# A change to a kernel

A Trainium2 kernel in Tile for eight cores. Each change is traced through the code before it is run; then its result is given, and at the end why.

## The inputs

From the reference program:

~~~python
kernel_name = 'mk_adj_resnorm_d2_adj_r2_be95af'
~~~

The reference program's inputs, by name, type and shape, before any split over the cores:

~~~text
x: bfloat16 [64, 128, 384]
adj: bfloat16 [64, 128, 128]
L0_gnn_W_left: bfloat16 [2, 384, 384]
L0_gnn_W_right: bfloat16 [2, 384, 384]
L0_gnn_W_lin: bfloat16 [2, 384, 384]
L0_gnn_b_lin: bfloat16 [2, 384]
L0_gnn_ln_a: bfloat16 [2, 384]
L0_gnn_ln_b: bfloat16 [2, 384]
L1_gnn_Wq: bfloat16 [384, 384]
L1_gnn_Wk: bfloat16 [384, 384]
L1_gnn_Wv: bfloat16 [384, 384]
L1_gnn_bv: bfloat16 [384]
L1_gnn_Wo: bfloat16 [384, 384]
L1_gnn_bo: bfloat16 [384]
~~~

## The kernel

This version passes the check below. Parts that the changes do not touch are left out, as marked.

~~~python
import math
from contextlib import ExitStack
from concourse import mybir
import concourse.tile as tile
from concourse.libnrt import PhysicalAddress, get_dma_mask_from_physical, logical_to_physical_core_id
BF = mybir.dt.bfloat16
F32 = mybir.dt.float32
AF = mybir.ActivationFunctionType
OP = mybir.AluOpType
CORES = ("core_a", "core_b", "hbm")
H = 384
NB = 8
SIZES = (1,) * 8
NS = len(SIZES)
SAFE = (1e-24, 1e24)
SAFE_ADJ = 20.0
FIRST = [sum(SIZES[:s]) for s in range(NS)]
WHERE = [(s, b) for s in range(NS) for b in range(SIZES[s])]
TEMPER_INV = float(1.0 / (384.0 ** 0.5))
SCALE = float(384.0 ** -0.5)
BESSEL = float((384.0 / 383.0) ** 0.5)
ROOT = float(384.0 ** -0.5)
LOGK = -22.0
KS = float(math.exp(LOGK))
LAT = {"ALL": 0.0, "PE": 197.0, "ACT": 155.0, "DVE": 135.0, "POOL": 85.0, "SP": 1300.0, "DMA": 0.0}
STAGGER = 2000.0
TURN_Z = (4, 5, 6, 7)
TURN_X = (0, 1, 2, 3, 4)
BANKS = {"b": 8}
BIAS = {"DVE": 100.0, "POOL": -200.0}
def input_shard_spec():
    return {"x": (CORES, None, None), "adj": (CORES, None, None)}
class Task:
    __slots__ = ("eng", "fn", "deps", "acq", "rel", "s", "succ", "cp", "ndep", "ready", "idx")
    def __init__(self, eng, fn, deps, acq, rel, s, ready, idx):
        self.eng, self.fn, self.acq, self.rel, self.s, self.ready, self.idx = eng, fn, acq, rel, s, ready, idx
        self.deps = [d for d in deps if d is not None]
        self.succ, self.cp, self.ndep = [], 0.0, len(self.deps)
        for d in self.deps:
            d.succ.append(self)
class Plan:
    def __init__(self):
        self.tasks = []
        self.busy = {}
    def add(self, eng, fn, deps=(), acq=None, rel=None, s=0, ready=0.0):
        t = Task(eng if isinstance(eng, dict) else dict([eng]), fn, deps, acq, rel, s, ready, len(self.tasks))
        self.tasks.append(t)
        return t
    def run(self):
        for t in reversed(self.tasks):
# ... lines 51 to 54 left out
        left = len(self.tasks)
# ... lines 56 to 91 left out
        return max(v for k, v in free.items() if k != "SP")
def mm(n, k=1):
    return k * (0.515 * n + 3.0)
def act(n, ptr=0, sb=False):
    return 0.833 * n + (92.0 if sb else 50.0) + 93.0 * ptr
def dve(n, x=1.0):
    return 1.04 * n / x + 65.0
def kernel(tc: tile.TileContext, ins: dict, outs: list) -> None:
    nc = tc.nc
    out = outs[0]
    V, S, G, PE = nc.vector, nc.scalar, nc.gpsimd, nc.tensor
    plan = Plan()
    add = plan.add
    with ExitStack() as es:
        cst = es.enter_context(tc.sbuf_pool(name="cst", bufs=1))
        big = es.enter_context(tc.sbuf_pool(name="big", bufs=1))
        wk = es.enter_context(tc.sbuf_pool(name="wk", bufs=4))
        sm = es.enter_context(tc.sbuf_pool(name="sm", bufs=8))
        ps = es.enter_context(tc.psum_pool(name="ps", bufs=8))
        def bank(shape, dt=F32):
            return ps.tile(shape, dt, name="bk", tag="b", bufs=8)
        x_sb = cst.tile([128, NB, H], BF, name="x_sb")
        adj_sb = cst.tile([128, NB, 128], BF, name="adj_sb")
        w = {}
        at = {}
        xin = ins["x"].rearrange("b p f -> p b f")
        ain = ins["adj"].rearrange("b p f -> p b f")
        queue = {"sp": 80.0, "act": 80.0, "pool": 2600.0, "gen": 0.0, "dma": 0.0, "done": []}
        def arrive(key, busy, eng=None, turn=False):
            done = queue["done"]
            if eng is nc.gpsimd:
# ... lines 123 to 136 left out
        def span(s):
            return slice(FIRST[s], FIRST[s] + SIZES[s])
        def after(key, b0, b1):
            for b in range(b0, b1):
                at["%s%d" % (key, b)] = at[key]
        def load_w(key, src, eng):
            w[key] = cst.tile([128, 3, H], BF, name="w_" + key)
            eng.dma_start(out=w[key][:], in_=src.rearrange("(c p) h -> p c h", p=128))
            arrive(key, 880, eng)
        def load_bc(key, src, eng):
            w[key] = cst.tile([128, H], BF, name="w_" + key)
            eng.dma_start(out=w[key][:], in_=src.rearrange("(o f) -> o f", o=1).broadcast_to([128, H]))
            arrive(key, 273, eng)
        def load_col(key, dst, src, eng):
            eng.dma_start(out=dst, in_=src.rearrange("(c p) -> p c", p=128), allow_slow_non_contiguous=True)
            arrive(key, 168, eng)
        def load_x(b0, b1):
            nc.sync.dma_start(out=x_sb[:, b0:b1], in_=xin[:, b0:b1])
            arrive("x", 290 * (b1 - b0))
            after("x", b0, b1)
        def per_stream(name, shape):
            return [big.tile(shape(SIZES[s]), BF, name="%s%d" % (name, s)) for s in range(NS)]
        hl = per_stream("hl", lambda g: [128, g, H + 1])
        vv = per_stream("vv", lambda g: [128, g, 12, 33])
        hT = per_stream("hT", lambda g: [128, 3, g * 128])
        gT = per_stream("gT", lambda g: [128, 3, 2, g * 128])
        qk = per_stream("qk", lambda g: [128, 3, 2, g * 128])
        xT = cst.tile([128, 3, NB * 128], BF, name="xT")
        adjT = cst.tile([128, NB, 128], BF, name="adjT")
        M2 = cst.tile([128, NB, 2, 128], BF, name="M2")
        EA = cst.tile([128, NB, 128], BF, name="EA")
        x1 = per_stream("x1", lambda g: [128, g, H])
        sends = [big.tile([128, H], BF, name="sd%d" % b) for b in range(NB)]
        wT = {}
        def load_wT(key, src):
            wT[key] = cst.tile([128, 3, H], BF, name="wT_" + key)
            nc.sync.dma_start_transpose(out=wT[key][:], in_=src[:, :])
            arrive("T" + key, 1008, None, True)
        def load_xT(b0, b1, eng):
            eng.dma_start_transpose(out=xT[:, :, b0 * 128:b1 * 128], in_=ins["x"][b0:b1].rearrange("b p f -> (b p) f"))
            arrive("xT", 336 * (b1 - b0), eng, True)
            after("xT", b0, b1)
        groups_a = ((0, 4), (4, 8))
        def load_aT(g, eng):
            b0, b1 = groups_a[g]
            eng.dma_start_transpose(out=adjT[:, b0:b1].rearrange("p b n -> p (b n)"), in_=ins["adj"][b0:b1].rearrange("b p f -> (b p) f"))
            arrive("aT%d" % g, 112 * (b1 - b0), eng, True)
        def load_a(g, eng):
            b0, b1 = groups_a[g]
            eng.dma_start(out=adj_sb[:, b0:b1], in_=ain[:, b0:b1])
            arrive("adj%d" % g, 182 * (b1 - b0), eng)
        abT = cst.tile([128, 2, 3], BF, name="abT")
        bvT = cst.tile([128, 3], BF, name="bvT")
        ident = cst.tile([128, 128], BF, name="ident")
        G.memset(ident[:], 1.0)
        half = cst.tile([128, 2], F32, name="half")
        nhalf = cst.tile([128, 3], F32, name="nhalf")
        G.memset(half[:], 0.5)
        logk = cst.tile([128, 1], F32, name="logk")
        G.memset(logk[:], LOGK)
        G.memset(nhalf[:, 0:2], -0.5)
        G.memset(nhalf[:, 2:3], -1.0)
        for s in range(NS):
            G.memset(hl[s][:, :, H:H + 1], 1.0)
            G.memset(vv[s][:, :, :, 32:33], 1.0)
        heat = bank([128, 128])
        for _ in range(30):
            PE.matmul(heat[:], lhsT=ident[:], rhs=ident[:], start=True, stop=True)
        G.affine_select(out=ident[:], in_=ident[:], compare_op=OP.is_equal, fill=0.0, base=0, pattern=[[-1, 128]], channel_multiplier=1)
        load_xT(0, 1, nc.sync)
        load_w("L0", ins["L0_gnn_W_left"][0], nc.scalar)
        load_w("R0", ins["L0_gnn_W_right"][0], nc.scalar)
        load_xT(1, 3, nc.sync)
        load_a(0, nc.gpsimd)
        load_aT(0, nc.sync)
        load_wT("N0", ins["L0_gnn_W_lin"][0])
        load_bc("bl0", ins["L0_gnn_b_lin"][0], nc.gpsimd)
        load_xT(3, 8, nc.sync)
        load_a(1, nc.gpsimd)
        load_aT(1, nc.sync)
        load_col("aT", abT[:, 0], ins["L0_gnn_ln_a"][0], nc.gpsimd)
        load_col("bT", abT[:, 1], ins["L0_gnn_ln_b"][0], nc.gpsimd)
        load_w("L1", ins["L0_gnn_W_left"][1], nc.sync)
        load_w("R1", ins["L0_gnn_W_right"][1], nc.sync)
        load_wT("N1", ins["L0_gnn_W_lin"][1])
        load_bc("bl1", ins["L0_gnn_b_lin"][1], nc.sync)
        load_bc("a1", ins["L0_gnn_ln_a"][1], nc.sync)
        load_bc("b1", ins["L0_gnn_ln_b"][1], nc.sync)
        load_x(0, 2)
        load_wT("q", ins["L1_gnn_Wq"])
        load_wT("k", ins["L1_gnn_Wk"])
        load_x(2, 8)
        load_wT("v", ins["L1_gnn_Wv"])
        load_wT("o", ins["L1_gnn_Wo"])
        load_col("bv", bvT[:], ins["L1_gnn_bv"], nc.sync)
        load_bc("bo", ins["L1_gnn_bo"], nc.sync)
        load_bc("bvr", ins["L1_gnn_bv"], nc.sync)
        abF = cst.tile([128, 2, 3], F32, name="abF")
        def copy(e, o, i):
            if e == "ACT":
                S.copy(out=o, in_=i)
            elif e == "DVE":
                V.tensor_copy(out=o, in_=i)
            else:
                G.tensor_copy(out=o, in_=i)
        def shift_x(e):
            G.dma_start(out=x_sb[:], in_=ins["L0_gnn_ln_b"][1].rearrange("(o q f) -> o q f", o=1, q=1).broadcast_to([128, NB, H]), accum_op=OP.add)
        xb_t = add(("POOL", 1050), shift_x, ready=max(at["x0"], at["x7"]))
        xb_t = add(("DMA", 5000), None, [xb_t])
        ab_t = add(("DVE", 70), lambda e: V.tensor_copy(out=abF[:], in_=abT[:]), ready=at["bT"])
        nb1 = cst.tile([128, H], BF, name="nb1")
        nb1_t = add(("DVE", 170), lambda e: V.tensor_scalar(out=nb1[:], in0=w["b1"][:], scalar1=-1.0, scalar2=None, op0=OP.mult), ready=at["b1"])
        omean = cst.tile([128, 4], F32, name="omean")
        def o_mean(e):
            for c in range(3):
                junk = wk.tile([128, H], BF, name="junk", bufs=2)
                S.activation(out=junk[:], in_=wT["o"][:, c, :], func=AF.Identity, scale=1.0 / H, accum_out=omean[:, c:c + 1])
        def bo_mean(e):
            junk = wk.tile([128, H], BF, name="junk", bufs=2)
            S.activation(out=junk[:], in_=w["bo"][:], func=AF.Identity, scale=1.0 / H, accum_out=omean[:, 3:4])
        def o_center(e):
            for c in range(3):
                (V if e == "DVE" else G).tensor_scalar(out=wT["o"][:, c, :], in0=wT["o"][:, c, :], scalar1=omean[:, c:c + 1], scalar2=None, op0=OP.subtract)
# ... lines 260 to 263 left out
        rep = cst.tile([128, 3, 128], BF, name="rep")
        rep_t = add(("DVE", 470), lambda e: V.tensor_copy(out=rep[:], in_=bvT[:].rearrange("p (c o) -> p c o", o=1).broadcast_to([128, 3, 128])), ready=at["bv"])
        def bo_pe(e):
            bob["p"] = p = bank([128, H])
            for c in range(3):
                PE.matmul(p[:], lhsT=rep[:, c, :], rhs=wT["o"][:, c, :], start=(c == 0), stop=(c == 2))
        bo_p = add(("PE", mm(H, 3)), bo_pe, [rep_t, oc_t], acq=("b", 1), ready=max(at["bo"], at["To"]), s=9000.0)
        bo_t = add(("DVE", dve(H)), lambda e: V.scalar_tensor_tensor(out=w["bo"][:], in0=bob["p"][:], scalar=omean[:, 3:4], in1=w["bo"][:], op0=OP.subtract, op1=OP.add), [bo_p, bm_t], rel=("b", 1))
        def tok_transpose(s, src_fn, deps, evac, ready=0.0):
            box = {}
            def pe(e):
                box["t"] = t = bank([128, 3, SIZES[s] * 128], BF)
                for c in range(3):
                    for b in range(SIZES[s]):
                        PE.transpose(t[:, c, b * 128:(b + 1) * 128], src_fn(b, c), ident[:])
            p = add(("PE", mm(128, 3 * SIZES[s])), pe, deps, acq=("b", 1), s=FIRST[s] * STAGGER, ready=ready)
            return evac(box, p)
        masks = []
        for g, (b0, b1) in enumerate(groups_a):
            n = (b1 - b0) * 128
            bb = slice(b0, b1)
            m0 = add(("POOL", 110 + 0.95 * n), lambda e, bb=bb, b0=b0, b1=b1: G.affine_select(out=M2[:, bb, 0, :], in_=adjT[:, bb], compare_op=OP.is_ge, fill=0.0, base=0, pattern=[[0, b1 - b0], [-1, 128]], channel_multiplier=1), ready=at["aT%d" % g])
            m1 = add(("POOL", 110 + 0.95 * n), lambda e, bb=bb, b0=b0, b1=b1: G.affine_select(out=M2[:, bb, 1, :], in_=adj_sb[:, bb], compare_op=OP.is_gt, fill=0.0, base=0, pattern=[[0, b1 - b0], [1, 128]], channel_multiplier=-1), ready=at["adj%d" % g])
            ea = add(("ACT", act(n, 0, True)), lambda e, bb=bb: S.activation(out=EA[:, bb], in_=adjT[:, bb], func=AF.Exp), s=12000.0, ready=at["aT%d" % g])
            masks.append((m0, m1, ea))
        def stream(s):
            GB = SIZES[s]
            TOK = GB * 128
            bs = range(GB)
            T = lambda eng, fn, deps=(), **k: add(eng, fn, deps, s=FIRST[s] * STAGGER, **k)
            ht = []
            htr = max(at["xT%d" % b] for b in range(FIRST[s], FIRST[s] + SIZES[s]))
            mine = [masks[g] for g, (b0, b1) in enumerate(groups_a) if b0 < FIRST[s] + GB and FIRST[s] < b1]
            mt = [m for g in mine for m in g[:2]]
            ea = [g[2] for g in mine]
            tok0 = slice(FIRST[s] * 128, (FIRST[s] + GB) * 128)
            hsrc = lambda l: xT[:, :, tok0] if l == 0 else hT[s][:]
            for l in range(2):
                gt = []
                for hc in range(3):
                    box = {}
                    def g_pe(e, hc=hc, box=box, l=l):
                        box["p"] = p = bank([128, 2, TOK])
                        for side, key in enumerate(("L%d" % l, "R%d" % l)):
                            for oc in range(3):
                                PE.matmul(p[:, side], lhsT=w[key][:, oc, hc * 128:(hc + 1) * 128], rhs=hsrc(l)[:, oc, :], start=(oc == 0), stop=(oc == 2))
                    p = T(("PE", mm(TOK, 6)), g_pe, ht, acq=("b", 1), ready=max(at["R%d" % l], htr))
                    gt.append(T({"ACT": act(2 * TOK), "DVE": dve(2 * TOK)}, lambda e, hc=hc, box=box: copy(e, gT[s][:, hc], box["p"][:]), [p], rel=("b", 1)))
                hlt = []
                for b in bs:
                    box = {}
                    def h_pe(e, b=b, box=box, l=l):
                        box["p"] = p = bank([128, H])
                        for hc in range(3):
                            PE.matmul(p[:], lhsT=hsrc(l)[:, hc, b * 128:(b + 1) * 128], rhs=wT["N%d" % l][:, hc, :], start=(hc == 0), stop=(hc == 2))
                    p = T(("PE", mm(H, 3)), h_pe, ht, acq=("b", 1), ready=max(at["TN%d" % l], htr))
                    hlt.append(T(("DVE", dve(H)), lambda e, b=b, box=box, l=l: V.tensor_tensor(out=hl[s][:, b, 0:H], in0=box["p"][:], in1=w["bl%d" % l][:], op=OP.add), [p], rel=("b", 1), ready=at["bl%d" % l]))
                st = {}
                def u_pe(e, st=st, l=l):
                    st["u"] = up = bank([128, GB, 2, 128])
                    for b in bs:
                        for hc in range(3):
                            PE.matmul(up[:, b], lhsT=hsrc(l)[:, hc, b * 128:(b + 1) * 128], rhs=gT[s][:, hc, :, b * 128:(b + 1) * 128], start=(hc == 0), stop=(hc == 2))
                def prod(e, st=st):
                    st["prod"] = t = wk.tile([128, GB, 2, 128], BF, name="prod")
                    V.tensor_tensor(out=t[:], in0=st["u"][:], in1=M2[:, span(s)], op=OP.mult)
                def usum(e, st=st):
                    st["us"] = t = wk.tile([128, GB, 128], BF, name="us")
                    eng = V if e == "DVE" else G
                    eng.tensor_tensor(out=t[:], in0=st["prod"][:, :, 0, :], in1=st["prod"][:, :, 1, :], op=OP.add)
                def uexp(e, st=st):
                    st["ex"] = t = wk.tile([128, GB, 128], BF, name="ex")
                    S.activation(out=t[:], in_=st["us"][:], func=AF.Exp, scale=TEMPER_INV, bias=logk[:])
                def emul(e, st=st):
                    st["eT"] = t = wk.tile([128, GB, 128], BF, name="eT")
                    eng = V if e == "DVE" else G
                    eng.tensor_tensor(out=t[:], in0=st["ex"][:], in1=adjT[:, span(s)], op=OP.mult)
# ... lines 341 to 347 left out
                for b in bs:
                    def c_pe(e, b=b, st=st):
                        st["c"][b] = c = bank([128, H + 1])
                        PE.matmul(c[:], lhsT=st["eT"][:, b, :], rhs=hl[s][:, b, :], start=True, stop=True)
                    def c_st(e, b=b, st=st):
                        if st["mv"][0] is None:
                            st["mv"][0] = sm.tile([128, GB, 2], F32, name="mv")
                            st["den"][0] = sm.tile([128, GB], F32, name="den")
                        c = st["c"][b]
                        q = sm.tile([128, 6], F32, name="st")
                        V.bn_stats(out=q[:], in_=c[:, 0:H])
                        V.bn_aggr(out=st["mv"][0][:, b, :], in_=q[:])
                        V.tensor_scalar(out=st["den"][0][:, b:b + 1], in0=c[:, H:H + 1], scalar1=1e-10 * KS, scalar2=1e-3, op0=OP.add, op1=OP.mult)
                    p = T(("PE", mm(H)), c_pe, [et, hlt[b]], acq=("b", 1))
                    ln.append(T(("DVE", 732), c_st, [p]))
                def powr(e, st=st):
                    st["sd"] = t = sm.tile([128, GB], F32, name="sdv")
                    G.tensor_tensor(out=t[:], in0=st["mv"][0][:, :, 1], in1=half[:, 0:GB], op=OP.pow)
                def small(e, st=st):
                    rr = sm.tile([128, GB], F32, name="rr")
                    st["r"] = r = sm.tile([128, GB], F32, name="r")
                    st["nb"] = nb = sm.tile([128, GB], F32, name="nb")
                    if e == "DVE":
                        V.scalar_tensor_tensor(out=rr[:], in0=st["sd"][:], scalar=BESSEL, in1=st["den"][0][:], op0=OP.mult, op1=OP.add)
                        V.reciprocal(out=r[:], in_=rr[:])
                        V.scalar_tensor_tensor(out=nb[:], in0=st["mv"][0][:, :, 0], scalar=-1.0, in1=r[:], op0=OP.mult, op1=OP.mult)
                    else:
                        G.tensor_scalar(out=rr[:], in0=st["sd"][:], scalar1=BESSEL, scalar2=st["den"][0][:], op0=OP.mult, op1=OP.add)
                        G.tensor_tensor(out=r[:], in0=rr[:], in1=nhalf[:, 2:3], op=OP.pow)
                        G.tensor_scalar(out=nb[:], in0=st["mv"][0][:, :, 0], scalar1=r[:], scalar2=-1.0, op0=OP.mult, op1=OP.mult)
# ... lines 378 to 380 left out
                for b in bs:
                    def zf(e, b=b, st=st):
                        st["z"][b] = z = wk.tile([128, H], BF, name="z", bufs=10)
                        if e == "ACT":
                            S.activation(out=z[:], in_=st["c"][b][:, 0:H], func=AF.Identity, scale=st["r"][:, b:b + 1], bias=st["nb"][:, b:b + 1])
                        else:
                            V.tensor_scalar(out=z[:], in0=st["c"][b][:, 0:H], scalar1=st["r"][:, b:b + 1], scalar2=st["nb"][:, b:b + 1], op0=OP.mult, op1=OP.add)
                    zt.append(T({"ACT": act(H, 2), "DVE": 585}, zf, [p], rel=("b", 1)))
                if l == 0:
                    def relu(box, p):
                        r = []
                        for c in range(3):
                            r.append(T(("ACT", act(TOK, 2)), lambda e, c=c: S.activation(out=hT[s][:, c, :], in_=box["t"][:, c, :], func=AF.Relu, scale=abF[:, 0, c:c + 1], bias=abF[:, 1, c:c + 1]), [p, ab_t], rel=("b", 1) if c == 2 else None))
                        return r
                    if s in TURN_Z:
                        def turn(e, st=st):
                            nc.sync.dma_start_transpose(out=hT[s][:], in_=st["z"][0][:])
# ... lines 398 to 403 left out
            xs = [x_sb[:, FIRST[s] + b, :] for b in bs]
            f = {"mv": [None]}
            ln = []
            for b in bs:
                z = lambda b=b, st=st: st["z"][b]
                def m1f(e, z=z):
                    (V if e == "DVE" else G).tensor_tensor(out=z()[:], in0=z()[:], in1=w["a1"][:], op=OP.mult)
                def a1f(e, z=z):
                    V.tensor_tensor(out=z()[:], in0=z()[:], in1=nb1[:], op=OP.max)
                def resid(e, z=z, b=b):
                    (V if e == "DVE" else G).tensor_tensor(out=xs[b], in0=z()[:], in1=xs[b], op=OP.add)
                def stats(e, b=b):
                    if f["mv"][0] is None:
                        f["mv"][0] = sm.tile([128, GB, 2], F32, name="mvx")
                    q = sm.tile([128, 6], F32, name="st")
                    V.bn_stats(out=q[:], in_=xs[b])
                    V.bn_aggr(out=f["mv"][0][:, b, :], in_=q[:])
                p = T({"DVE": dve(H, 2), "POOL": 866}, m1f, [zt[b]], ready=at["b1"])
                p = T(("DVE", dve(H, 2)), a1f, [p, nb1_t])
                p = T({"DVE": dve(H, 2), "POOL": 866}, resid, [p, xb_t])
                ln.append(T(("DVE", 671), stats, [p]))
            def pw(e):
                f["r"] = r = sm.tile([128, GB], F32, name="rx")
                G.tensor_scalar(out=r[:], in0=f["mv"][0][:, :, 1], scalar1=1e-5, scalar2=None, op0=OP.add)
                G.tensor_tensor(out=r[:], in0=r[:], in1=nhalf[:, 0:GB], op=OP.pow)
            p = T(("POOL", 740 + 160 * GB), pw, ln)
            x1t = []
            for b in bs:
                x1t.append(T({"DVE": 290}, lambda e, b=b: (V if e == "DVE" else G).tensor_scalar(out=x1[s][:, b, :], in0=xs[b], scalar1=f["mv"][0][:, b, 0:1], scalar2=f["r"][:, b:b + 1], op0=OP.subtract, op1=OP.mult), [p]))
            trp = []
            def ev(box, p):
                trp.append(p)
                return [T({"DVE": dve(3 * TOK, 2), "ACT": act(3 * TOK)}, lambda e: copy(e, hT[s][:], box["t"][:]), [p], rel=("b", 1))]
            if s in TURN_X:
                trp.append(T(("SP", 1250), lambda e: nc.sync.dma_start_transpose(out=hT[s][:], in_=x1[s][:, 0, :]), x1t))
                ht = trp
                turned.append(trp[0])
            else:
                ht = tok_transpose(s, lambda b, c: x1[s][:, b, c * 128:(c + 1) * 128], x1t, ev)
            x1b = [T({"POOL": 866, "DVE": dve(H, 2)}, lambda e, b=b: (V if e == "DVE" else G).tensor_tensor(out=x1[s][:, b, :], in0=x1[s][:, b, :], in1=w["bo"][:], op=OP.add), [trp[0], bo_t]) for b in bs]
            qkt = []
            for c in range(3):
                box = {}
                def qk_pe(e, c=c, box=box):
                    box["p"] = p = bank([128, 2, TOK])
                    for i, key in enumerate("qk"):
                        for hc in range(3):
                            PE.matmul(p[:, i], lhsT=wT[key][:, hc, c * 128:(c + 1) * 128], rhs=hT[s][:, hc, :], start=(hc == 0), stop=(hc == 2))
                p = T(("PE", mm(TOK, 6)), qk_pe, ht, acq=("b", 1), ready=at["Tk"])
                qkt.append(T({"ACT": act(2 * TOK), "DVE": dve(2 * TOK)}, lambda e, c=c, box=box: copy(e, qk[s][:, c], box["p"][:]), [p], rel=("b", 1)))
            vt = []
            for b in bs:
                box = {}
                def v_pe(e, b=b, box=box):
                    box["p"] = p = bank([128, 12, 32])
                    for hc in range(3):
                        PE.matmul(p[:], lhsT=hT[s][:, hc, b * 128:(b + 1) * 128], rhs=wT["v"][:, hc, :], start=(hc == 0), stop=(hc == 2))
                p = T(("PE", mm(H, 3)), v_pe, ht, acq=("b", 1), ready=at["Tv"])
                vt.append(T({"ACT": act(H), "DVE": dve(H)}, lambda e, b=b, box=box: copy(e, vv[s][:, b, :, 0:32], box["p"][:]), [p], rel=("b", 1)))
            for b in bs:
                held.append(attn(s, b, qkt, vt[b], ea, x1b[b]))
        def attn(s, b, qkt, vt, ea, x1b):
            T = lambda eng, fn, deps=(), **k: add(eng, fn, deps, s=(FIRST[s] + b) * STAGGER, **k)
            tk = slice(b * 128, (b + 1) * 128)
            d = {}
            def s_pe(e):
                d["banks"] = banks = [bank([128, 3, 128]) for _ in range(4)]
                for c in range(3):
                    for j in range(4):
                        pr = slice(32 * j, 32 * j + 32)
                        PE.matmul(banks[j][:, c, :], lhsT=qk[s][pr, c, 1, tk], rhs=qk[s][pr, c, 0, tk], start=True, stop=True)
            sp = T(("PE", 305), s_pe, qkt, acq=("b", 4))
            pt = []
            for j in range(4):
                def ex(e, j=j):
                    if "P" not in d:
                        d["P"] = wk.tile([128, 4, 3, 128], BF, name="P")
                    S.activation(out=d["P"][:, j], in_=d["banks"][j][:], func=AF.Exp, scale=SCALE)
                pt.append(T(("ACT", act(H)), ex, [sp], rel=("b", 1)))
            pmt = []
            for j in (0, 2):
                def pm(e, j=j):
                    Pf = d["P"][:, j:j + 2].rearrange("p j c n -> p (j c) n")
                    V.tensor_tensor(out=Pf, in0=Pf, in1=EA[:, FIRST[s] + b, :].rearrange("p (o n) -> p o n", o=1).broadcast_to([128, 6, 128]), op=OP.mult)
                pmt.append(T(("DVE", 467), pm, pt[j:j + 2] + ea))
            def pv(e):
                d["o"] = o = bank([128, 12, 33])
                for c in range(3):
                    for j in range(4):
                        h = c * 4 + j
                        PE.matmul(o[:, h, :], lhsT=d["P"][:, j, c, :], rhs=vv[s][:, b, h, :], start=True, stop=True)
            p = T(("PE", 310), pv, pmt + [vt], acq=("b", 1))
            def nrm(e):
                rs = RS[:, FIRST[s] + b].rearrange("p (h o) -> p h o", o=1)
                V.reciprocal(out=rs, in_=d["o"][:, :, 32:33])
                d["on"] = o = wk.tile([128, 12, 32], BF, name="o")
                V.tensor_tensor(out=o[:], in0=d["o"][:, :, 0:32], in1=rs.broadcast_to([128, 12, 32]), op=OP.mult)
            p = nt = T(("DVE", 736), nrm, [p], rel=("b", 1))
            def tr(e):
                d["t"] = t = bank([128, 3, 128], BF)
                of = d["on"][:].rearrange("p h d -> p (h d)")
                for c in range(3):
                    PE.transpose(t[:, c, :], of[:, c * 128:(c + 1) * 128], ident[:])
            p = T(("PE", mm(128, 3)), tr, [p], acq=("b", 1))
            def oc(e):
                d["oT"] = o = wk.tile([128, 3, 128], BF, name="oT")
                copy(e, o[:], d["t"][:])
            p = T({"DVE": dve(H, 2), "ACT": act(H)}, oc, [p], rel=("b", 1))
            def wo(e):
                d["y"] = y = bank([128, H])
                PE.matmul(y[:], lhsT=ident[:], rhs=x1[s][:, b, :], start=True, stop=False)
            def wo2(e):
                y = d["y"]
                for c in range(3):
                    PE.matmul(y[:], lhsT=d["oT"][:, c, :], rhs=wT["o"][:, c, :], start=False, stop=(c == 2))
            q = T(("PE", mm(H)), wo, [nt, x1b], acq=("b", 1))
            p = T(("PE", mm(H, 3)), wo2, [p, q])
            def st(e):
                if e == "ACT":
                    d["var"] = v = sm.tile([128, 1], F32, name="vary")
                    junk = wk.tile([128, H], BF, name="junk", bufs=2)
                    S.activation(out=junk[:], in_=d["y"][:], func=AF.Square, scale=ROOT, accum_out=v[:])
                else:
                    mv = sm.tile([128, 2], F32, name="mvy")
                    q = sm.tile([128, 6], F32, name="st")
                    V.bn_stats(out=q[:], in_=d["y"][:])
                    V.bn_aggr(out=mv[:], in_=q[:])
                    d["var"] = mv[:, 1:2]
            p = T({"ACT": 465, "DVE": 667}, st, [p])
            def pw(e):
                d["r"] = r = sm.tile([128, 1], F32, name="ry")
                G.tensor_scalar(out=r[:], in0=d["var"][:], scalar1=1e-5, scalar2=None, op0=OP.add)
                G.tensor_tensor(out=r[:], in0=r[:], in1=nhalf[:, 0:1], op=OP.pow)
            p = T(("POOL", 790), pw, [p])
            def yf(e):
                if e == "ACT":
                    S.activation(out=sends[FIRST[s] + b][:], in_=d["y"][:], func=AF.Identity, scale=d["r"][:])
                else:
                    V.tensor_scalar(out=sends[FIRST[s] + b][:], in0=d["y"][:], scalar1=d["r"][:], scalar2=None, op0=OP.mult)
            return nt, T({"DVE": 530, "ACT": act(H, 1)}, yf, [p], rel=("b", 1))
        held = []
        turned = []
        RS = cst.tile([128, NB, 12], F32, name="RS")
        ones = cst.tile([128, 1], F32, name="ones")
        G.memset(ones[:], 1.0)
        amax = cst.tile([128, 1], F32, name="amax")
        rng = cst.tile([128, 2], F32, name="rng")
        def adj_range(e, g):
            b0, b1 = groups_a[g]
            V.tensor_reduce(out=rng[:, g:g + 1], in_=adj_sb[:, b0:b1].rearrange("p b n -> p (b n)"), axis=mybir.AxisListType.X, op=OP.max, apply_absolute_value=True)
        def adj_test(e):
            V.tensor_scalar(out=amax[:], in0=rng[:, 0:1], scalar1=rng[:, 1:2], scalar2=SAFE_ADJ, op0=OP.max, op1=OP.is_le)
        adj_r = [add(("DVE", 605), lambda e, g=g: adj_range(e, g), s=9000.0, ready=at["adj%d" % g] + 500.0) for g in range(2)]
        adj_ok = add(("DVE", 130), adj_test, adj_r, s=20000.0)
        def test(e):
            r = RS[:].rearrange("p b h -> p (b h)")
            t = sm.tile([128, 12 * NB], F32, name="ok", bufs=1)
            V.tensor_scalar(out=t[:], in0=r, scalar1=SAFE[0], scalar2=None, op0=OP.is_ge)
            V.scalar_tensor_tensor(out=t[:], in0=r, scalar=SAFE[1], in1=t[:], op0=OP.is_le, op1=OP.mult)
            V.scalar_tensor_tensor(out=t[:], in0=r, scalar=1.0 / 128.0, in1=t[:], op0=OP.not_equal, op1=OP.mult, accum_out=good[:])
        def total(e):
            fb["n"] = p = bank([1, 1])
            PE.matmul(p[:], lhsT=good[:], rhs=ones[:], start=True, stop=False)
            PE.matmul(p[:], lhsT=amax[:], rhs=ones[:], start=False, stop=True)
        def flag(e):
            V.tensor_scalar(out=bad[:], in0=fb["n"][:].broadcast_to([1, 16]), scalar1=128.0 * (12 * NB + 1) - 0.5, scalar2=None, op0=OP.is_lt)
        def tell(e):
            cc = chan["cc"]
            cc.remote_dma_broadcast_einops(bads[:], bad[:], remote_sem=cc.sems[NB], repeat="R p f -> S p R f")
            cc.wait_inc(cc.sems[NB], 16, acquire=[bads[:]])
        def worst(e):
            V.tensor_reduce(out=any_bad[:], in_=bads[:].rearrange("p r f -> p (r f)"), axis=mybir.AxisListType.X, op=OP.max)
        def guard(e):
            v = nc.values_load(any_bad[0:1, 0:1], min_val=0, max_val=1)
            fb["p"] = bank([128, 3, 128])
            fb["t"] = bank([128, 3, 128], BF)
            fb["y"] = bank([128, H])
            with tc.If(v == 1):
                for b in range(NB):
                    exact(b)
                resend()
        good = cst.tile([128, 1], F32, name="good")
        bad = cst.tile([1, 16], F32, name="bad")
        bads = cst.tile([1, 8, 16], F32, name="bads")
        any_bad = cst.tile([1, 1], mybir.dt.int32, name="any_bad")
        fb = {
            "o": cst.tile([128, 12, 32], BF, name="fb_o"),
            "a": cst.tile([128, 3, 128], F32, name="fb_a"),
            "e": cst.tile([128, 3, 128], BF, name="fb_e"),
            "x": cst.tile([128, 3, 128], BF, name="fb_x"),
            "b": cst.tile([128, 3, 32], BF, name="fb_b"),
            "s": [cst.tile([128, 3], F32, name="fb_s%d" % i) for i in range(5)],
            "mv": cst.tile([128, 2], F32, name="fb_mv"),
            "st": cst.tile([128, 6], F32, name="fb_st"),
            "r": cst.tile([128, 1], F32, name="fb_r"),
        }
        def exact(n):
            s, b = WHERE[n]
            tk = slice(b * 128, (b + 1) * 128)
            X = mybir.AxisListType.X
# ... lines 604 to 607 left out
            for j in range(4):
# ... lines 609 to 623 left out
                V.reciprocal(out=r[:], in_=sm_[:])
                V.scalar_tensor_tensor(out=mn[:], in0=pad[:], scalar=-1.0, in1=r[:], op0=OP.mult, op1=OP.mult)
                V.tensor_tensor(out=r[:], in0=r[:], in1=mn[:], op=OP.add)
                V.tensor_tensor(out=pe[:], in0=pe[:], in1=wide(r, 128), op=OP.mult)
                t = fb["t"]
                for c in range(3):
                    PE.transpose(t[:, c, :], pe[:, c, :], ident[:])
                et = fb["x"]
                S.copy(out=et[:], in_=t[:])
                q = fb["y"][:, 0:96].rearrange("p (c d) -> p c d", d=32)
                for c in range(3):
                    PE.matmul(q[:, c], lhsT=et[:, c, :], rhs=vv[s][:, b, c * 4 + j, 0:32], start=True, stop=True)
                pb = fb["b"]
                V.tensor_tensor(out=pb[:], in0=bvv[:, :, j, :], in1=wide(pad, 32), op=OP.mult)
                V.tensor_tensor(out=ov[:, :, j, :], in0=q, in1=pb[:], op=OP.subtract)
            project(n, o)
        def project(n, o):
            s, b = WHERE[n]
            t = fb["t"]
            of = o[:].rearrange("p h d -> p (h d)")
            for c in range(3):
                PE.transpose(t[:, c, :], of[:, c * 128:(c + 1) * 128], ident[:])
            oT = fb["x"]
            S.copy(out=oT[:], in_=t[:])
            y = fb["y"]
            PE.matmul(y[:], lhsT=ident[:], rhs=x1[s][:, b, :], start=True, stop=False)
            for c in range(3):
                PE.matmul(y[:], lhsT=oT[:, c, :], rhs=wT["o"][:, c, :], start=False, stop=(c == 2))
            mv = fb["mv"]
            q = fb["st"]
            V.bn_stats(out=q[:], in_=y[:])
            V.bn_aggr(out=mv[:], in_=q[:])
            r = fb["r"]
            G.tensor_scalar(out=r[:], in0=mv[:, 1:2], scalar1=1e-5, scalar2=None, op0=OP.add)
            G.tensor_tensor(out=r[:], in0=r[:], in1=nhalf[:, 0:1], op=OP.pow)
            V.tensor_scalar(out=sends[n][:], in0=y[:], scalar1=mv[:, 0:1], scalar2=r[:], op0=OP.subtract, op1=OP.mult)
        groups = [list(range(8))]
        o4 = out.rearrange("(r b) p f -> p r b f", r=8)
        rvs = [big.tile([128, 8, H], BF, name="rv%d" % b) for b in range(NB)]
        chan = {}
        again = nc.dram_tensor("again", [8, NB, 128, H], BF)
        def meet():
            chan["cc"] = chan["late"].enter_context(tc.collective(replica_groups=groups, shared_outs=[t[:] for t in rvs] + [bads[:], again[:]], sems=NB + 3))
        def route(arm):
            rank = arm.logical % 8
            phys = lambda r: logical_to_physical_core_id(arm.logical - rank + r, arm.node_id_4, trn_type="TRN2")
            if rank:
                pa = PhysicalAddress.from_phys(phys(0), node_id=arm.node_id_4)
                return rank, dict(pid=pa.pnc, routing_id=pa.rid, dma_engine_mask=get_dma_mask_from_physical(arm.pa.phys, phys(0)))
            return 0, sum(bin(get_dma_mask_from_physical(phys(r), arm.pa.phys)).count("1") for r in range(1, 8))
        def send(b):
            rv, mine = rvs[b], sends[b]
            cc = chan["cc"]
            parts = [(cc.sems[b], slice(0, 128))] if b < NB - 1 else [(cc.sems[b], slice(0, 64)), (cc.sems[NB + 2], slice(64, 128))]
            for arm in tc.SwitchCoreId([mybir.EngineType.Pool, mybir.EngineType.SP], n=128):
                rank, way = route(arm)
                if rank:
                    for sem, pr in parts:
                        cc.remote_dma(rv[pr, rank], mine[pr], remote_sem=sem, **way)
                else:
                    cc.wait_entry_barrier(synchronizes=[rv[:]])
                    nc.sync.dma_start(out=o4[:, 0, b, :], in_=mine[:])
                    for sem, pr in parts:
                        cc.wait_inc(sem, way, acquire=[rv[pr]])
                    for sem, pr in parts:
                        if len(parts) == 1:
                            nc.sync.dma_start(out=o4[:, 1:4, b, :], in_=rv[:, 1:4])
                            nc.sync.dma_start(out=o4[:, 4:8, b, :], in_=rv[:, 4:8])
                        else:
                            nc.sync.dma_start(out=o4[pr, 1:8, b, :], in_=rv[pr, 1:8])
        def resend():
            cc, sem = chan["cc"], chan["cc"].sems[NB + 1]
            for arm in tc.SwitchCoreId([mybir.EngineType.Pool, mybir.EngineType.SP], n=128):
                rank, way = route(arm)
                if rank:
                    for b in range(NB):
                        cc.remote_dma(again[rank, b], sends[b][:], remote_sem=sem, **way)
                else:
                    cc.wait_entry_barrier(synchronizes=[again[:]])
                    cc.wait_inc(sem, NB * way, acquire=[again[:]])
                    for b in range(NB):
                        nc.sync.dma_start(out=o4[:, 0, b, :], in_=sends[b][:])
                    for r in range(1, 8):
                        nc.sync.dma_start(out=out[r * NB:(r + 1) * NB].rearrange("b p f -> (b p f)"), in_=again[r].rearrange("b p f -> (b p f)"))
        for s in range(NS):
            stream(s)
        met = add(("POOL", 100), lambda e: meet(), turned + [held[0][0]])
        plan.busy["SP"] = queue["sp"]
        sent = [add(("POOL", 400), lambda e, b=b: send(b), [held[b][1], met], s=b * STAGGER - 20000.0) for b in range(NB)]
        p = add(("DVE", 700), test, [h[0] for h in held])
        p = add(("PE", 150), total, [p, adj_ok], acq=("b", 1))
        p = add(("DVE", 80), flag, [p], rel=("b", 1))
        p = add(("POOL", 700), tell, [p])
        p = add(("DVE", 200), worst, [p] + sent)
        add(("ALL", 850), guard, [p], acq=("b", 3), rel=("b", 3))
        ET = mybir.EngineType
        with tc.manual_schedule(engines={ET.PE, ET.Activation, ET.DVE, ET.Pool}):
            with ExitStack() as late:
# ... lines 722 to 724 left out
~~~

## The check

Each version is built for the chip and then run in the instruction-level simulator with its race detector on. The run must end, and the outputs must be finite and agree with the reference within bounds. A version can fail by a data race, a semaphore race, a deadlock, NaN or inf, wrong values, a read of memory that it has not written, or a refusal by the build. The simulator fills memory that was never written with NaN and refuses most reads of bytes that still belong to an earlier tile. Tile gives a tile its slot at its first write; tiles of one tag take their slots in the order in which the code first writes them, while other ready work may be reordered; a deadlock over slots is found when the kernel is built.

## Change 1, to the kernel above

~~~diff
--- before.py
+++ after.py
@@ -20,6 +20,7 @@
 SCALE = float(384.0 ** -0.5)
 BESSEL = float((384.0 / 383.0) ** 0.5)
 ROOT = float(384.0 ** -0.5)
+EPS2 = (0.061767578125, math.sqrt(384.0e-5 - 0.061767578125 ** 2))
 LOGK = -22.0
 KS = float(math.exp(LOGK))
 LAT = {"ALL": 0.0, "PE": 197.0, "ACT": 155.0, "DVE": 135.0, "POOL": 85.0, "SP": 1300.0, "DMA": 0.0}
@@ -165,7 +166,7 @@
         adjT = cst.tile([128, NB, 128], BF, name="adjT")
         M2 = cst.tile([128, NB, 2, 128], BF, name="M2")
         EA = cst.tile([128, NB, 128], BF, name="EA")
-        x1 = per_stream("x1", lambda g: [128, g, H])
+        x1 = per_stream("x1", lambda g: [128, g, H + 2])
         sends = [big.tile([128, H], BF, name="sd%d" % b) for b in range(NB)]
         wT = {}
         def load_wT(key, src):
@@ -197,14 +198,16 @@
         G.memset(nhalf[:, 0:2], -0.5)
         G.memset(nhalf[:, 2:3], -1.0)
         for s in range(NS):
+            for k in range(2):
+                G.memset(x1[s][:, :, H + k:H + k + 1], EPS2[k])
             G.memset(hl[s][:, :, H:H + 1], 1.0)
             G.memset(vv[s][:, :, :, 32:33], 1.0)
         heat = bank([128, 128])
         for _ in range(30):
             PE.matmul(heat[:], lhsT=ident[:], rhs=ident[:], start=True, stop=True)
         G.affine_select(out=ident[:], in_=ident[:], compare_op=OP.is_equal, fill=0.0, base=0, pattern=[[-1, 128]], channel_multiplier=1)
+        load_w("L0", ins["L0_gnn_W_left"][0], nc.sync)
         load_xT(0, 1, nc.sync)
-        load_w("L0", ins["L0_gnn_W_left"][0], nc.scalar)
         load_w("R0", ins["L0_gnn_W_right"][0], nc.scalar)
         load_xT(1, 3, nc.sync)
         load_a(0, nc.gpsimd)
@@ -300,14 +303,30 @@
             hsrc = lambda l: xT[:, :, tok0] if l == 0 else hT[s][:]
             for l in range(2):
                 gt = []
+                first = s == 0 and l == 0
+                boxes = [{} for _ in range(3)]
+                def g_half(e, hc, side, box, l=l):
+                    if side == 0:
+                        box["p"] = bank([128, 2, TOK])
+                    key = ("L%d" if side == 0 else "R%d") % l
+                    for oc in range(3):
+                        PE.matmul(box["p"][:, side], lhsT=w[key][:, oc, hc * 128:(hc + 1) * 128], rhs=hsrc(l)[:, oc, :], start=(oc == 0), stop=(oc == 2))
+                pre = []
+                if first:
+                    def left(e, boxes=boxes, g_half=g_half):
+                        for hc in range(3):
+                            g_half(e, hc, 0, boxes[hc])
+                    pre = [T(("PE", 963), left, [], acq=("b", 3), ready=max(at["L0"], htr))]
                 for hc in range(3):
-                    box = {}
-                    def g_pe(e, hc=hc, box=box, l=l):
-                        box["p"] = p = bank([128, 2, TOK])
-                        for side, key in enumerate(("L%d" % l, "R%d" % l)):
-                            for oc in range(3):
-                                PE.matmul(p[:, side], lhsT=w[key][:, oc, hc * 128:(hc + 1) * 128], rhs=hsrc(l)[:, oc, :], start=(oc == 0), stop=(oc == 2))
-                    p = T(("PE", mm(TOK, 6)), g_pe, ht, acq=("b", 1), ready=max(at["R%d" % l], htr))
+                    box = boxes[hc]
+                    def g_pe(e, hc=hc, box=box, first=first, g_half=g_half):
+                        if not first:
+                            g_half(e, hc, 0, box)
+                        g_half(e, hc, 1, box)
+                    if first:
+                        p = T(("PE", 200), g_pe, pre, ready=at["R0"])
+                    else:
+                        p = T(("PE", mm(TOK, 6)), g_pe, ht, acq=("b", 1), ready=max(at["R%d" % l], htr))
                     gt.append(T({"ACT": act(2 * TOK), "DVE": dve(2 * TOK)}, lambda e, hc=hc, box=box: copy(e, gT[s][:, hc], box["p"][:]), [p], rel=("b", 1)))
                 hlt = []
                 for b in bs:
@@ -429,18 +448,18 @@
             p = T(("POOL", 740 + 160 * GB), pw, ln)
             x1t = []
             for b in bs:
-                x1t.append(T({"DVE": 290}, lambda e, b=b: (V if e == "DVE" else G).tensor_scalar(out=x1[s][:, b, :], in0=xs[b], scalar1=f["mv"][0][:, b, 0:1], scalar2=f["r"][:, b:b + 1], op0=OP.subtract, op1=OP.mult), [p]))
+                x1t.append(T({"DVE": 290}, lambda e, b=b: (V if e == "DVE" else G).tensor_scalar(out=x1[s][:, b, 0:H], in0=xs[b], scalar1=f["mv"][0][:, b, 0:1], scalar2=f["r"][:, b:b + 1], op0=OP.subtract, op1=OP.mult), [p]))
             trp = []
             def ev(box, p):
                 trp.append(p)
                 return [T({"DVE": dve(3 * TOK, 2), "ACT": act(3 * TOK)}, lambda e: copy(e, hT[s][:], box["t"][:]), [p], rel=("b", 1))]
             if s in TURN_X:
-                trp.append(T(("SP", 1250), lambda e: nc.sync.dma_start_transpose(out=hT[s][:], in_=x1[s][:, 0, :]), x1t))
+                trp.append(T(("SP", 1250), lambda e: nc.sync.dma_start_transpose(out=hT[s][:], in_=x1[s][:, 0, 0:H]), x1t))
                 ht = trp
                 turned.append(trp[0])
             else:
                 ht = tok_transpose(s, lambda b, c: x1[s][:, b, c * 128:(c + 1) * 128], x1t, ev)
-            x1b = [T({"POOL": 866, "DVE": dve(H, 2)}, lambda e, b=b: (V if e == "DVE" else G).tensor_tensor(out=x1[s][:, b, :], in0=x1[s][:, b, :], in1=w["bo"][:], op=OP.add), [trp[0], bo_t]) for b in bs]
+            x1b = [T({"POOL": 866, "DVE": dve(H, 2)}, lambda e, b=b: (V if e == "DVE" else G).tensor_tensor(out=x1[s][:, b, 0:H], in0=x1[s][:, b, 0:H], in1=w["bo"][:], op=OP.add), [trp[0], bo_t]) for b in bs]
             qkt = []
             for c in range(3):
                 box = {}
@@ -510,37 +529,38 @@
                 copy(e, o[:], d["t"][:])
             p = T({"DVE": dve(H, 2), "ACT": act(H)}, oc, [p], rel=("b", 1))
             def wo(e):
-                d["y"] = y = bank([128, H])
+                d["y"] = y = bank([128, H + 2])
                 PE.matmul(y[:], lhsT=ident[:], rhs=x1[s][:, b, :], start=True, stop=False)
             def wo2(e):
                 y = d["y"]
                 for c in range(3):
-                    PE.matmul(y[:], lhsT=d["oT"][:, c, :], rhs=wT["o"][:, c, :], start=False, stop=(c == 2))
+                    PE.matmul(y[:, 0:H], lhsT=d["oT"][:, c, :], rhs=wT["o"][:, c, :], start=False, stop=(c == 2))
             q = T(("PE", mm(H)), wo, [nt, x1b], acq=("b", 1))
             p = T(("PE", mm(H, 3)), wo2, [p, q])
             def st(e):
-                if e == "ACT":
-                    d["var"] = v = sm.tile([128, 1], F32, name="vary")
-                    junk = wk.tile([128, H], BF, name="junk", bufs=2)
-                    S.activation(out=junk[:], in_=d["y"][:], func=AF.Square, scale=ROOT, accum_out=v[:])
-                else:
-                    mv = sm.tile([128, 2], F32, name="mvy")
-                    q = sm.tile([128, 6], F32, name="st")
-                    V.bn_stats(out=q[:], in_=d["y"][:])
-                    V.bn_aggr(out=mv[:], in_=q[:])
-                    d["var"] = mv[:, 1:2]
-            p = T({"ACT": 465, "DVE": 667}, st, [p])
+                d["var"] = v = sm.tile([128, 1], F32, name="vary")
+                junk = wk.tile([128, H + 2], BF, name="junk", bufs=2)
+                S.activation(out=junk[:], in_=d["y"][:], func=AF.Square, scale=ROOT, accum_out=v[:])
+            p = T(("ACT", 467), st, [p])
             def pw(e):
                 d["r"] = r = sm.tile([128, 1], F32, name="ry")
-                G.tensor_scalar(out=r[:], in0=d["var"][:], scalar1=1e-5, scalar2=None, op0=OP.add)
-                G.tensor_tensor(out=r[:], in0=r[:], in1=nhalf[:, 0:1], op=OP.pow)
-            p = T(("POOL", 790), pw, [p])
-            def yf(e):
-                if e == "ACT":
-                    S.activation(out=sends[FIRST[s] + b][:], in_=d["y"][:], func=AF.Identity, scale=d["r"][:])
-                else:
-                    V.tensor_scalar(out=sends[FIRST[s] + b][:], in0=d["y"][:], scalar1=d["r"][:], scalar2=None, op0=OP.mult)
-            return nt, T({"DVE": 530, "ACT": act(H, 1)}, yf, [p], rel=("b", 1))
+                G.tensor_tensor(out=r[:], in0=d["var"][:], in1=nhalf[:, 0:1], op=OP.pow)
+            p = T(("POOL", 505), pw, [p])
+            full = sends[FIRST[s] + b]
+            halves = (slice(0, 208), slice(208, H)) if FIRST[s] + b == NB - 1 else (slice(0, H),)
+            done = []
+            for k, cs in enumerate(halves):
+                n = cs.stop - cs.start
+                def yf(e, cs=cs):
+                    if e == "ACT":
+                        S.activation(out=full[:, cs], in_=d["y"][:, cs], func=AF.Identity, scale=d["r"][:])
+                    else:
+                        V.tensor_scalar(out=full[:, cs], in0=d["y"][:, cs], scalar1=d["r"][:], scalar2=None, op0=OP.mult)
+                both = {"DVE": dve(n) + 60.0, "ACT": act(n, 1)}
+                if len(halves) == 2:
+                    both = ("ACT", both["ACT"]) if k == 0 else ("DVE", both["DVE"])
+                done.append(T(both, yf, [p], rel=("b", 1) if k == 0 else None))
+            return nt, done
         held = []
         turned = []
         RS = cst.tile([128, NB, 12], F32, name="RS")
@@ -646,7 +666,7 @@
             oT = fb["x"]
             S.copy(out=oT[:], in_=t[:])
             y = fb["y"]
-            PE.matmul(y[:], lhsT=ident[:], rhs=x1[s][:, b, :], start=True, stop=False)
+            PE.matmul(y[:], lhsT=ident[:], rhs=x1[s][:, b, 0:H], start=True, stop=False)
             for c in range(3):
                 PE.matmul(y[:], lhsT=oT[:, c, :], rhs=wT["o"][:, c, :], start=False, stop=(c == 2))
             mv = fb["mv"]
@@ -702,14 +722,14 @@
                     cc.wait_entry_barrier(synchronizes=[again[:]])
                     cc.wait_inc(sem, NB * way, acquire=[again[:]])
                     for b in range(NB):
-                        nc.sync.dma_start(out=o4[:, 0, b, :], in_=sends[b][:])
+                        G.dma_start(out=o4[:, 0, b, :], in_=sends[b][:])
                     for r in range(1, 8):
-                        nc.sync.dma_start(out=out[r * NB:(r + 1) * NB].rearrange("b p f -> (b p f)"), in_=again[r].rearrange("b p f -> (b p f)"))
+                        G.dma_start(out=out[r * NB:(r + 1) * NB].rearrange("b p f -> (b p f)"), in_=again[r].rearrange("b p f -> (b p f)"))
         for s in range(NS):
             stream(s)
         met = add(("POOL", 100), lambda e: meet(), turned + [held[0][0]])
         plan.busy["SP"] = queue["sp"]
-        sent = [add(("POOL", 400), lambda e, b=b: send(b), [held[b][1], met], s=b * STAGGER - 20000.0) for b in range(NB)]
+        sent = [add(("POOL", 400), lambda e, b=b: send(b), held[b][1] + [met], s=b * STAGGER - 20000.0) for b in range(NB)]
         p = add(("DVE", 700), test, [h[0] for h in held])
         p = add(("PE", 150), total, [p, adj_ok], acq=("b", 1))
         p = add(("DVE", 80), flag, [p], rel=("b", 1))
~~~

### Trace

1. Hunks in order.
(a) New constant `EPS2`.
(b) `x1` grows from [128, g, 384] to [128, g, 386] bf16.
(c) Two `G.memset` per stream fill columns 384 and 385 of `x1`. `load_w("L0", ...)` moves from the scalar queue to sync, ahead of the first `load_xT`.
(d) The first layer's gate matmuls for stream 0 split into `left` (3 banks at once) and right halves.
(e) `x1` readers and writers take `0:H`.
(f) `y` becomes [128, 386] in PSUM. `st` is ACT only, `pw` loses its add, and `yf` splits in two for block 7. `attn` returns `nt` and a list.
(g) `project` reads `0:H`.
(h) `resend` output DMAs move to `G`.
(i) `sent` concatenates lists.

2. Do the constants carry the epsilon? 0.061767578125 × 32 = 1.9765625 = 1 + 125/128, exact in bf16. Its square is 0.00381523. The rest of 0.00384 is about 2.477e-5, whose root is about 0.004977. Rounding this to bf16 alters the sum by well under one part in a thousand. `Square` with `scale=ROOT` sums y²/384 over 386 columns, so the two extras add (0.00384)/384 = 1e-5. That is the dropped `scalar1=1e-5`, and `pow` with `nhalf[:, 0:1]` = -0.5 follows. The sum is a variance only if the row mean is zero. `x1` is normalised, and `o_center` and `bo_t` subtract means, while `yf` never subtracted one. The removed DVE branch is therefore no loss.

3. Who writes columns 384 and 385 before `wo` reads them? With GB = 1, `G.memset(x1[s][:, :, H + k:H + k + 1], EPS2[k])` covers column 384 for k=0 and 385 for k=1, for s = 0 to 7. Later writers, the `tensor_scalar` and the `bo` add, stop at `0:H`, so nothing overwrites the pair. The starts, 768 and 770 bytes, are multiples of the 2-byte element. Tile orders the Pool memset before the PE read of the same tile.

4. Does a shape break elsewhere? `in_=x1[s][:, 0, 0:H]` is again 128 × 384, matching hT's 3 × 128 after transposing. Its start is the tile's own start, because `0:H` begins at column 0. `tok_transpose` slices c*128 to 384 at most. `project` uses `0:H` against `fb["y"]`, [128, 384]. The growth per stream is 4 bytes before padding, too small for a space sum.

5. The accumulation in `y`. `bank([128, H + 2])` is 386 × 4 = 1544 bytes, below 2048. `wo` with `start=True` overwrites all 386 columns with identity times `x1`. Then `wo2` adds to `y[:, 0:H]` with `start=False`, three times, stopping at c=2. The matmul with `stop=True` does not write columns 384 and 385. Is this an open group when `st` reads? The Trainium skill's PSUM page says that `last_mm` has no observable effect and that a synchronised read of a partial sum is permitted. The bits are set for all columns by `wo`, so 0:384 accumulates. The extra columns hold the identity product as soon as `wo` ends. How the check itself treats a narrower stop is not printed; no printed line refuses it.

6. `left` by hand. For hc=0, 1, 2 `g_half(e, hc, 0, boxes[hc])` allocates `box["p"]` and runs three matmuls into `box["p"][:, 0]`, 128 columns. Each box owns its own dict, since `boxes = [{} for _ in range(3)]`. `g_pe` then has `first=True` and runs only side 1, three matmuls with start at oc=0. Does that second `start=True` destroy side 0? It clears bits over the bank, not data, and side 0's sum is already complete. The copy of `box["p"][:]` then sees both sides.

7. Closures and dependencies there. `l`, `first` and `g_half` are default arguments, and `hsrc(0)` is `xT[:, :, tok0]`. `left` reads `w["L0"]` and `xT`, both DMA targets that Tile tracks; `ready` is only a plan estimate. `g_pe` lists `pre`, so `box["p"]` exists before it is emitted. For l=1 and the other streams `first` is False, and side 0 then side 1 run in one task as before.

8. Slots of tag "b". `acq=("b", 3)` is matched by three gate copies with `rel=("b", 1)`, and the right tasks acquire none. The count balances at 3 − 3. Can PE stall on itself? Right halves need `R0`, a load that depends on no PE work, and new banks are emitted only under the eight-count. The body of `run` is partly left out.

9. `yf` for block 7: ACT reads `y[:, 0:208]` and DVE reads `y[:, 208:384]` of one bank. Reads against reads collide on silicon. `d["y"]` is one tile, and Tile serialises any same-bank pair of two engines within a tensor, so these follow each other. The two outputs are disjoint columns of `full`, together 0 to 384. `send(7)` waits on `held[7][1]`, a list of both tasks, and Tile also tracks the tile.

10. `rel` sits only on the ACT half (k=0). The plan could count the bank free before the DVE half is emitted. The true slot frees only after both readers. Trouble would need a PE allocation with all eight banks taken and a DVE instruction ahead of the half that needs that PE result. In the plan the half itself needs only `pw`. Late work is `total` with 1 bank and `guard` with 3. Near block 7's end few other banks are live, so a cycle is remote, though not excluded by a printed line.

11. `st` on ACT: `junk` now has [128, 386] beside [128, 384] under one tag; a tag's slots take the largest size. `d["var"]` is a fresh [128, 1] tile, written by `accum_out` before `pw`. `pow` on Pool takes SBUF operands only.

12. Queues. Sync now issues the L0 load, then the transpose of block 0. A plain load beside a transpose needs no wait by the DMA page, and the transposes all stay on one queue. `resend` on `G` writes `out` from `sends` and `again`: plain copies, same dtype, legal on SWDGE. Are earlier SP writes to `out` finished first? That is a write-after-write on one DRAM tensor, which Tile tracks across queues. The `cc.wait_inc` with `acquire=[again[:]]` still precedes. This runs only when `v == 1`.

13. List handling: `held[b][1] + [met]` is list plus list; `held[0][0]` and `h[0]` still pick `nt`. No index fails.

14. Weighing. No certain fault appears. The remote ones are the early bank release in step 10 and the check's view of the narrower stop in step 5. The riskiest new access is ACT and DVE reading block 7's bank, closed by Tile's same-bank serialisation on the single tile `d["y"]`. The forecast is that the version should pass.

Verdict before the run: it passes the check (chance of passing: 82 in 100).

### Result

The version passed the check.

## Why change 1 passed

A near version read memory that it had not written, or went out of bounds:

~~~text
concourse.bass_interp.WorkerFailure: Worker process crashed during simulation: 1 (exit code 1), 2 (exit code 1), 3 (exit code 1), 4 (exit code 1), 5 (exit code 1), 6 (exit code 1), 7 (exit code 1), 8 (exit code 1)
Worker 1 raised RuntimeError: Attempt to read data for sbuf tensor hT0_127 (id: 24) accessed memory that's uninitialized
(The other workers' errors are in this exception's `raised`, and on stderr.)
~~~

From that version to this one:

~~~diff
--- before.py
+++ after.py
@@ -314,5 +314,5 @@
                 pre = []
                 if first:
-                    def left(e, boxes=boxes):
+                    def left(e, boxes=boxes, g_half=g_half):
                         for hc in range(3):
                             g_half(e, hc, 0, boxes[hc])
~~~

The place that could most easily have broken is the new `left` task for stream 0, layer 0. Tasks are collected by `add` and their functions are called later, after the `for l in range(2)` loop has ended; the calling lines of `run` are left out. Each pass of that loop redefines `g_half`, and each definition freezes its layer with `l=l`. A free name `g_half` inside `left` would therefore mean the last definition, with `l` = 1.

In the passing version `left(e, boxes=boxes, g_half=g_half)` captures the layer-0 function. It reads `w["L0"]` and `xT[:, :, tok0]`.

The near version lacked only that default. Its `left` would have run `g_half` with `l` = 1, reading `w["L1"]` and, through `hsrc(1)`, `hT[0][:]`, which is written only after layer 0. The message names `hT0_127` as uninitialized, which fits exactly. `g_pe` already carried `g_half=g_half`, so only `left` was exposed.

The deciding rule is Python's own: it looks up a closure's free name at call time and a default argument at definition time. The message confirms the read.

On a chip. No chip run of this version is shown, and a pass in the simulator leaves that open.

The trace in hindsight. The forecast was right. Step 7 decided it, with "`l`, `first` and `g_half` are default arguments" and `hsrc(0)` as `xT[:, :, tok0]`. It did not say that tasks run after the loop, nor what a missing default would read, and the weighing named block 7's bank as the riskiest access instead. Steps 8 and 10 rest partly on the left-out body of `run`. The pass settles, for this build and simulation, the slot doubt of step 10 and the check's view of the narrower stop in step 5. Whether the `resend` path of step 12 ran is not shown.

To carry over. When a helper defined inside a loop is called from a task that runs after the loop, check that every caller keeps the helper of its own pass, for example as a default argument, as well as the helper capturing the loop index.
